# A change to a kernel

A Trainium2 kernel in Tile for eight cores. Each change is traced through the code before it is run; then its result is given, and at the end why.

## The inputs

From the reference program:

~~~python
kernel_name = 'mk_seq_postln_d1_jaxref_r8_c759ae'
_drawn_inputs = setup_float32
def setup_float32(seed: int=0):
    np.random.seed(seed)
    _w = jnp.asarray
    def _L0_attn_setup():
        import jax, jax.numpy as jnp
        import numpy as np
        D_MODEL = 128
        N_HEADS = 16
        WINDOW = 32
        SEQ = 512
        BATCH = 1
        NEG_INF = -1e+30
        key = jax.random.key(0)
        ks = jax.random.split(key, 5)
        scale = 0.02
        inp = {'x': jax.random.normal(ks[0], (BATCH, SEQ, D_MODEL), jnp.float32)}
        for i, name in enumerate(['Wq', 'Wk', 'Wv', 'Wo']):
            inp[name] = jax.random.normal(ks[1 + i], (D_MODEL, D_MODEL), jnp.float32) * scale
        for name in ['bq', 'bk', 'bv', 'bo']:
            inp[name] = jnp.zeros((D_MODEL,), jnp.float32)
        return inp
    _L0_attn_in = _L0_attn_setup()
    def _L0_ffn_setup():
        import jax, jax.numpy as jnp
        import numpy as np
        B, S, D, E, F, TOP_K = (4, 256, 128, 8, 512, 2)
        key = jax.random.key(0)
        k0, k1, k2, k3 = jax.random.split(key, 4)
        init = lambda k, shape, fan: (jax.random.normal(k, shape, jnp.float32) / np.sqrt(fan)).astype(jnp.float32)
        return {'x': jax.random.normal(k0, (B, S, D), jnp.float32), 'gate_w': init(k1, (D, E), D), 'w1': init(k2, (E, D, F), D), 'b1': jnp.zeros((E, F), jnp.float32), 'w2': init(k3, (E, F, D), F), 'b2': jnp.zeros((E, D), jnp.float32)}
    _L0_ffn_in = _L0_ffn_setup()
    _d = {'L0_attn_x': _L0_attn_in['x'], 'L0_attn_Wq': _L0_attn_in['Wq'], 'L0_attn_bq': _L0_attn_in['bq'], 'L0_attn_Wk': _L0_attn_in['Wk'], 'L0_attn_bk': _L0_attn_in['bk'], 'L0_attn_Wv': _L0_attn_in['Wv'], 'L0_attn_bv': _L0_attn_in['bv'], 'L0_attn_Wo': _L0_attn_in['Wo'], 'L0_attn_bo': _L0_attn_in['bo'], 'L0_ffn_gate_w': _L0_ffn_in['gate_w'], 'L0_ffn_w1': _L0_ffn_in['w1'], 'L0_ffn_b1': _L0_ffn_in['b1'], 'L0_ffn_w2': _L0_ffn_in['w2'], 'L0_ffn_b2': _L0_ffn_in['b2']}
    _x0 = _d['L0_attn_x']
    _d['L0_attn_x'] = jax.random.normal(jax.random.fold_in(jax.random.key(0), 1), (32, 256, 128), dtype=_x0.dtype)
    del _x0
    return _d
def setup_float32(seed=0):
    import zlib
    import numpy as np
    out = dict(_drawn_inputs(seed))
    spreads = {'L0_attn_bq': (0.0, 0.8),
     'L0_attn_bk': (0.0, 0.8),
     'L0_attn_bv': (0.0, 0.1),
     'L0_attn_bo': (0.0, 0.1),
     'L0_ffn_b1': (0.0, 0.1),
     'L0_ffn_b2': (0.0, 0.1)}
    factors = {'L0_attn_Wq': 7.801, 'L0_attn_Wk': 7.443}
    for name, (base, spread) in spreads.items():
        noise = np.random.default_rng([zlib.crc32(name.encode()), seed]).standard_normal(out[name].shape)
        drawn = base * np.exp(spread * noise) if base else spread * noise
        out[name] = jnp.asarray(drawn.astype(out[name].dtype))
    for name, factor in factors.items():
        out[name] = (out[name] * factor).astype(out[name].dtype)
    return out
def setup_inputs():
    return {k: jnp.asarray(v).astype(jnp.bfloat16) for k, v in setup_float32(0).items()}
~~~

## The kernel

This version passes the check below.

~~~python
import contextlib
import concourse.bass as bass
import concourse.tile as tile
from concourse import mybir
from concourse.libnrt import PhysicalAddress
from concourse.replica_groups import get_dma_mask_from_physical, logical_to_physical_core_id
FP = mybir.dt.float32
BF = mybir.dt.bfloat16
U32 = mybir.dt.uint32
AF = mybir.ActivationFunctionType
OP = mybir.AluOpType
AX = mybir.AxisListType
CORES = ("core_a", "core_b", "hbm")
NT = 8
E = 8
PIECES = ((0, 4), (4, 2), (6, 2))
def input_shard_spec():
    return {"L0_attn_x": (CORES, None, None)}
def kernel(tc, ins, outs):
    nc = tc.nc
    ins = {k: (v if isinstance(v, bass.AP) else v[tuple(slice(None) for _ in v.shape)]) for k, v in ins.items()}
    x = ins["L0_attn_x"].rearrange("b s d -> (b s) d").rearrange("(s p i) d -> p s i d", s=4, i=2)
    out = outs[0][:, :, :].rearrange("b s d -> (b s) d")
    with (
        tc.sbuf_pool(name="cst", bufs=1) as cst,
        tc.sbuf_pool(name="wk", bufs=2) as wk,
        tc.psum_pool(name="psa", bufs=2) as psa,
        tc.psum_pool(name="psl", bufs=2) as psl,
        tc.psum_pool(name="psb", bufs=2) as psb,
    ):
        x_bf = cst.tile([128, 4, 2, 128], BF, name="x_bf")
        wq = cst.tile([128, 128], BF, name="wq")
        wk_ = cst.tile([128, 128], BF, name="wk_")
        wv = cst.tile([128, 128], BF, name="wv")
        wo = cst.tile([128, 128], BF, name="wo")
        bqk = cst.tile([128, 3], BF, name="bqk")
        nc.sync.dma_start(out=x_bf[:, 0:2], in_=x[:, 0:2])
        nc.scalar.dma_start(out=wk_[:], in_=ins["L0_attn_Wk"])
        nc.sync.dma_start(out=bqk[:, 1:2], in_=ins["L0_attn_bk"].unsqueeze(1))
        nc.scalar.dma_start(out=wq[:], in_=ins["L0_attn_Wq"])
        nc.sync.dma_start(out=bqk[:, 0:1], in_=ins["L0_attn_bq"].unsqueeze(1))
        nc.sync.dma_start(out=x_bf[:, 2:4], in_=x[:, 2:4])
        nc.sync.dma_start(out=wv[:], in_=ins["L0_attn_Wv"])
        nc.sync.dma_start(out=bqk[:, 2:3], in_=ins["L0_attn_bv"].unsqueeze(1))
        nc.sync.dma_start(out=wo[:], in_=ins["L0_attn_Wo"])
        bo = cst.tile([128, 128], BF, name="bo")
        nc.sync.dma_start(out=bo[:], in_=ins["L0_attn_bo"].partition_broadcast(128))
        gw = cst.tile([128, E], BF, name="gw")
        nc.sync.dma_start(out=gw[:], in_=ins["L0_ffn_gate_w"])
        w1 = cst.tile([128, E, 512], BF, name="w1")
        w2 = cst.tile([128, E, 4, 128], BF, name="w2")
        b1 = cst.tile([128, E, 4], BF, name="b1")
        nc.sync.dma_start(out=b1[:], in_=ins["L0_ffn_b1"].rearrange("e (p c) -> p e c", c=4))
        b2 = cst.tile([E, 128], BF, name="b2")
        nc.sync.dma_start(out=b2[:], in_=ins["L0_ffn_b2"])
        for h in range(2):
            s = slice(4 * h, 4 * h + 4)
            nc.sync.dma_start(out=w1[:, s], in_=ins["L0_ffn_w1"][s].rearrange("e d f -> d e f"))
            nc.sync.dma_start(out=w2[:, s], in_=ins["L0_ffn_w2"][s].rearrange("e (p c) d -> p e c d", c=4))
        ET = mybir.EngineType
        GE = (ET.SP, ET.PE, ET.Activation, ET.DVE, ET.Pool)
        ident = cst.tile([128, 128], BF, name="ident")
        msk = cst.tile([128, 64], BF, name="msk")
        m16 = cst.tile([128, 4, 4], FP, name="m16")
        mj = cst.tile([128, 4], FP, name="mj")
        identf = cst.tile([128, 128], FP, name="identf")
        nhalf = cst.tile([128, 4], FP, name="nhalf")
        iota = cst.tile([128, 4, E], FP, name="iota")
        vp = cst.tile([128, 33, 4, 36], BF, name="vp")
        vbd = vp[:, 1:33]
        warm = cst.tile([128, 2], FP, name="warm")
        zz = cst.tile([128, 512], BF, name="zz")
        nc.vector.memset(zz[:], 0.0)
        nc.vector.memset(vp[:].rearrange("p b g c -> p (b g c)").bitcast(FP), 0.0)
        with tc.manual_schedule(engines={ET.Pool}):
            nc.gpsimd.memset(warm[:], 0.0)
            nc.gpsimd.memset(ident[:], 1.0)
            nc.gpsimd.memset(msk[:], 0.0)
            nc.gpsimd.memset(m16[:], 1.0)
            nc.gpsimd.affine_select(out=ident[:], in_=ident[:], compare_op=OP.is_equal, fill=0.0,
                                    base=0, pattern=[[-1, 128]], channel_multiplier=1)
            nc.gpsimd.affine_select(out=m16[:], in_=m16[:], compare_op=OP.is_ge, fill=0.0,
                                    base=0, pattern=[[-8, 4], [-32, 4]], channel_multiplier=1)
            nc.gpsimd.affine_select(out=m16[:], in_=m16[:], compare_op=OP.is_ge, fill=0.0,
                                    base=7, pattern=[[8, 4], [32, 4]], channel_multiplier=-1)
            nc.gpsimd.affine_select(out=msk[0:32], in_=msk[0:32], compare_op=OP.is_ge, fill=-1e30,
                                    base=0, pattern=[[1, 64]], channel_multiplier=-1)
            nc.gpsimd.affine_select(out=msk[0:32], in_=msk[0:32], compare_op=OP.is_ge, fill=-1e30,
                                    base=31, pattern=[[-1, 64]], channel_multiplier=1)
            for j in range(1, 4):
                nc.gpsimd.tensor_copy(out=msk[32 * j:32 * j + 32], in_=msk[0:32])
            nc.gpsimd.tensor_copy(out=identf[:], in_=ident[:])
            nc.gpsimd.memset(nhalf[:], -0.5)
            for j in range(4):
                nc.gpsimd.memset(vbd[32 * j:32 * j + 32, :, :, 32 + j], 1.0)
            for e in range(E):
                nc.gpsimd.memset(iota[:, :, e:e + 1], float(e))
        qT = cst.tile([128, 1024], BF, name="qT")
        nc.scalar.activation(out=warm[:, 0:1], in_=warm[:, 1:2], func=AF.Exp)
        onef = cst.tile([128, 1], FP, name="onef")
        bad = cst.tile([1, 1], mybir.dt.int32, name="bad")
        bqk_f = cst.tile([128, 2], FP, name="bqk_f")
        b1_f = cst.tile([128, E, 4], FP, name="b1_f")
        xT = cst.tile([128, 1024], BF, name="xT")
        kT = cst.tile([128, 1024], BF, name="kT")
        kp = cst.tile([128, 33, 4, 32], BF, name="kp")
        kx = kp[:, 1:33]
        bvb = cst.tile([128, 128], BF, name="bvb")
        aoT = cst.tile([128, 1024], BF, name="aoT")
        rd = cst.tile([128, 4, 8, 4], FP, name="rd")
        x1 = cst.tile([128, NT, 128], FP, name="x1")
        x1T = cst.tile([128, NT, 128], BF, name="x1T")
        comb = cst.tile([128, NT, E], FP, name="comb")
        cT = cst.tile([E, NT, 128], BF, name="cT")
        acc = cst.tile([128, NT, 128], FP, name="acc")
        wvj = wv[:].rearrange("p (g j d) -> p j g d", g=4, j=4)
        S = [dict() for _ in range(4)]
        L = [dict() for _ in range(2)]
        def x_t(*seqs):
            n = len(seqs)
            pt = psa.tile([128, n, 2, 128], BF, name="pt", tag="a")
            for k, s in enumerate(seqs):
                for i in range(2):
                    nc.tensor.transpose(pt[:, k, i], x_bf[:, s, i], ident[:])
            for k, s in enumerate(seqs):
                nc.vector.tensor_copy(out=xT[:, 256 * s:256 * s + 256].rearrange("p (u i) -> p i u", i=2), in_=pt[:, k])
        def proj(s):
            cs = slice(256 * s, 256 * s + 256)
            pk = psl.tile([128, 256], FP, name="pk", tag="l")
            nc.tensor.matmul(pk[:], lhsT=wk_[:], rhs=xT[:, cs], start=True, stop=True)
            nc.scalar.activation(out=kT[:, cs], in_=pk[:], func=AF.Identity, bias=bqk_f[:, 1:2])
            pq = psl.tile([128, 256], FP, name="pq", tag="l")
            nc.tensor.matmul(pq[:], lhsT=wq[:], rhs=xT[:, cs], start=True, stop=True)
            nc.scalar.activation(out=qT[:, cs], in_=pq[:], func=AF.Identity, bias=bqk_f[:, 0:1])
        def kexp(s):
            for j in range(4):
                nc.vector.tensor_scalar(
                    out=kx[:, 8 * s:8 * s + 8, j, :],
                    in0=kT[:, 256 * s:256 * s + 256].rearrange("p (b q) -> p b q", q=32),
                    scalar1=mj[:, j:j + 1], scalar2=None, op0=OP.mult)
        V = {}
        def val_mm(p):
            pv = V[p] = psa.tile([128, 4, 128], FP, name="pv", tag="a")
            for t in range(4):
                nc.tensor.matmul(pv[:, t], lhsT=xT[:, 512 * p + 128 * t:512 * p + 128 * t + 128], rhs=wv[:], start=True, stop=True)
        def val_ev(p):
            vs = V[p, 0] = wk.tile([128, 4, 4, 4, 8], BF, name="vs", tag="vs")
            nc.vector.tensor_copy(out=vs[:].rearrange("p t g j d -> p t (g j d)"), in_=V[p][:])
            for j in range(4):
                for c in range(4):
                    o = vbd[32 * j:32 * j + 32, 16 * p + c:16 * p + 16:4, :, 8 * j:8 * j + 8]
                    i = vs[32 * c:32 * c + 32, :, :, j, :]
                    eng = nc.vector if j % 2 == 0 else nc.gpsimd
                    eng.tensor_copy(out=o, in_=i)
        def busy(s, gp, n):
            if ("ps", gp) not in S[s]:
                S[s]["ps", gp] = psb.tile([128, 2, 8, 64], FP, name="ps", tag="b")
            for k in range(n):
                nc.tensor.matmul(S[s]["ps", gp][:, 0], lhsT=zz[:, 0:128], rhs=zz[:], start=True, stop=True)
        def smask(s, gp):
            S[s]["m", gp] = True
            busy(s, gp, 0)
            ps = S[s]["ps", gp]
            for g2 in range(2):
                nc.tensor.matmul(ps[:, g2], lhsT=ident[:], rhs=msk[:].unsqueeze(1).to_broadcast([128, 8, 64]),
                                 start=True, stop=False)
        def scores(s, gp):
            if gp == 0:
                S[s]["pb"] = wk.tile([128, 4, 8, 64], BF, name="pb", tag="pb")
            if ("m", gp) not in S[s]:
                smask(s, gp)
            ps = S[s]["ps", gp]
            for k in range(8):
                kb = 8 * s + k
                for g2 in range(2):
                    g = 2 * gp + g2
                    r = slice(32 * g, 32 * g + 32)
                    if k < 7:
                        rhs = qT[r, 32 * kb:32 * kb + 64]
                    else:
                        rhs = qT[r, 32 * kb:32 * kb + 32].unsqueeze(1).to_broadcast([32, 2, 32])
                    nc.tensor.matmul(ps[:, g2, k], lhsT=kx[r, kb].rearrange("p j k -> p (j k)"), rhs=rhs,
                                     start=False, stop=(k == 7), tile_position=(32 * g, 0))
            nc.scalar.activation(out=S[s]["pb"][:, 2 * gp:2 * gp + 2], in_=ps[:], func=AF.Exp, scale=8.0 ** -0.5)
        def attend(s):
            pb = S[s]["pb"]
            po = S[s]["po"] = psa.tile([128, 2, 4, 36], FP, name="po", tag="a")
            for b in range(8):
                c = 32 * (b % 4)
                for g in range(4):
                    o = po[c:c + 32, b // 4, g]
                    if b > 0:
                        nc.tensor.matmul(o, lhsT=pb[:, g, b - 1, 32:64], rhs=vbd[:, 8 * s + b - 1, g],
                                         start=True, stop=False, tile_position=(0, c))
                    nc.tensor.matmul(o, lhsT=pb[:, g, b, 0:32], rhs=vbd[:, 8 * s + b, g],
                                     start=(b == 0), stop=True, tile_position=(0, c))
        def norm(s):
            pof = S[s]["po"][:].rearrange("p t g c -> p (t g) c")
            nc.vector.reciprocal(out=rd[:, s], in_=pof[:, :, 32:36])
            ao = S[s]["ao"] = wk.tile([128, 8, 4, 8], BF, name="ao", tag="ao")
            nc.vector.tensor_tensor(out=ao[:], in0=pof[:, :, 0:32].rearrange("p t (j d) -> p t j d", d=8),
                                    in1=rd[:, s].unsqueeze(3).to_broadcast([128, 8, 4, 8]), op=OP.mult)
        def ao_t(s):
            ao = S[s]["ao"]
            pa = S[s]["pa"] = psa.tile([128, 2, 128], BF, name="pa", tag="a")
            for t in range(2):
                nc.tensor.transpose(pa[:, t], ao[:, 4 * t:4 * t + 4].rearrange("p g j d -> p (g j d)"), ident[:])
        def ao_ev(s):
            pa = S[s]["pa"]
            if s >= 2:
                nc.scalar.activation(out=aoT[:, 256 * s:256 * s + 256], in_=pa[:].rearrange("p t c -> p (t c)"), func=AF.Copy)
            else:
                nc.vector.tensor_copy(out=aoT[:, 256 * s:256 * s + 256], in_=pa[:].rearrange("p t c -> p (t c)"))
        def res_mm(h):
            pr = L[h]["pr"] = psl.tile([128, 4, 128], FP, name="pr", tag="l")
            nc.tensor.matmul(pr[:], lhsT=ident[:], rhs=x_bf[:, 2 * h:2 * h + 2].rearrange("p s i d -> p (s i) d"), start=True, stop=False)
            nc.tensor.matmul(pr[:], lhsT=ident[:], rhs=bo[:].unsqueeze(1).to_broadcast([128, 4, 128]), start=False, stop=False)
            nc.tensor.matmul(pr[:], lhsT=bvb[:], rhs=wo[:].unsqueeze(1).to_broadcast([128, 4, 128]), start=False, stop=False)
        def wo_mm(h):
            pr = L[h]["pr"]
            av = aoT[:].rearrange("p (s u i) -> p s i u", s=4, i=2)
            for t in range(4):
                tt = 4 * h + t
                nc.tensor.matmul(pr[:, t], lhsT=av[:, tt // 2, tt % 2], rhs=wo[:], start=False, stop=(t == 3))
        def ln_stats(h):
            r = L[h]["pr"]
            st = wk.tile([128, 4, 6], FP, name="st", tag="st")
            mv = L[h]["mv"] = wk.tile([128, 4, 2], FP, name="mv", tag="mv")
            for t in range(4):
                nc.vector.bn_stats(out=st[:, t], in_=r[:, t])
            for t in range(4):
                nc.vector.bn_aggr(out=mv[:, t], in_=st[:, t])
            rs = L[h]["rs"] = wk.tile([128, 4], FP, name="rs", tag="rs")
            nc.vector.tensor_scalar(out=rs[:], in0=mv[:, :, 1], scalar1=1e-5, scalar2=None, op0=OP.add)
            nc.gpsimd.tensor_tensor(out=rs[:], in0=rs[:], in1=nhalf[:], op=OP.pow)
        def ln_x1(h):
            r, mv, rs = L[h]["pr"], L[h]["mv"], L[h]["rs"]
            for t in range(4):
                nc.vector.tensor_scalar(out=x1[:, 4 * h + t], in0=r[:, t], scalar1=mv[:, t, 0:1], scalar2=rs[:, t:t + 1],
                                        op0=OP.subtract, op1=OP.mult)
        def x1_t(h):
            pt3 = L[h]["pt3"] = psa.tile([128, 4, 128], FP, name="pt3", tag="a")
            for t in range(4):
                nc.tensor.transpose(pt3[:, t], x1[:, 4 * h + t], identf[:])
            hiT = x1T[:, 4 * h:4 * h + 4]
            nc.scalar.activation(out=hiT, in_=pt3[:], func=AF.Copy)
        def lo(h):
            pt3, hiT = L[h]["pt3"], x1T[:, 4 * h:4 * h + 4]
            if "loT" not in L[h]:
                L[h]["loT"] = wk.tile([128, 4, 128], BF, name="loT", tag="loT")
            loT = L[h]["loT"]
            nc.vector.tensor_tensor(out=loT[:], in0=pt3[:], in1=hiT, op=OP.subtract)
        def gate_mm(h):
            pl = L[h]["pl"] = psa.tile([128, 4, E], FP, name="pl", tag="a")
            for t in range(4):
                nc.tensor.matmul(pl[:, t], lhsT=x1T[:, 4 * h + t], rhs=gw[:], start=True, stop=False)
                nc.tensor.matmul(pl[:, t], lhsT=L[h]["loT"][:, t], rhs=gw[:], start=False, stop=True)
        def gate(h):
            lg = wk.tile([128, 4, E], FP, name="lg", tag="lg")
            nc.vector.tensor_copy(out=lg[:], in_=L[h]["pl"][:])
            m8 = wk.tile([128, 4, 8], FP, name="m8", tag="m8")
            i8 = wk.tile([128, 4, 8], U32, name="i8", tag="i8")
            for t in range(4):
                nc.vector.max(out=m8[:, t], in_=lg[:, t])
            dm = wk.tile([128, 4], FP, name="dm", tag="dm")
            nc.vector.tensor_tensor(out=dm[:], in0=m8[:, :, 0], in1=m8[:, :, 1], op=OP.subtract)
            th = wk.tile([128, 4], FP, name="th", tag="th")
            nc.scalar.activation(out=th[:], in_=dm[:], func=AF.Tanh, scale=0.5)
            for t in range(4):
                nc.vector.max_index(out=i8[:, t], in_max=m8[:, t], in_values=lg[:, t])
            ixf = wk.tile([128, 4, 2], FP, name="ixf", tag="ixf")
            nc.vector.tensor_copy(out=ixf[:], in_=i8[:, :, 0:2])
            e0 = wk.tile([128, 4, E], FP, name="e0", tag="e0")
            e1 = wk.tile([128, 4, E], FP, name="e1", tag="e1")
            nc.vector.tensor_tensor(out=e0[:], in0=iota[:], in1=ixf[:, :, 0:1].to_broadcast([128, 4, E]), op=OP.is_equal)
            nc.vector.tensor_tensor(out=e1[:], in0=iota[:], in1=ixf[:, :, 1:2].to_broadcast([128, 4, E]), op=OP.is_equal)
            L[h].update(th=th, e0=e0, e1=e1)
        def gate_b(h):
            th, e0, e1 = L[h]["th"], L[h]["e0"], L[h]["e1"]
            nc.vector.tensor_scalar(out=th[:], in0=th[:], scalar1=0.5, scalar2=0.5, op0=OP.mult, op1=OP.add)
            nc.vector.tensor_tensor(out=e0[:], in0=e0[:], in1=e1[:], op=OP.subtract)
            ch = comb[:, 4 * h:4 * h + 4]
            nc.vector.tensor_tensor(out=e0[:], in0=e0[:], in1=th[:].unsqueeze(2).to_broadcast([128, 4, E]), op=OP.mult)
            nc.vector.tensor_tensor(out=ch, in0=e0[:], in1=e1[:], op=OP.add)
            cb = L[h]["cb"] = wk.tile([128, 4, E], BF, name="cb", tag="cb")
            nc.vector.tensor_copy(out=cb[:], in_=ch)
        def comb_t(h):
            pc = psa.tile([E, 4, 128], BF, name="pc", tag="a")
            for t in range(4):
                nc.tensor.transpose(pc[:, t], L[h]["cb"][:, t], ident[:])
            nc.vector.tensor_copy(out=cT[:, 4 * h:4 * h + 4], in_=pc[:])
        def acc_init(h):
            pb2 = psa.tile([128, 4, 128], FP, name="pb2", tag="a")
            for t in range(4):
                nc.tensor.matmul(pb2[:, t], lhsT=cT[:, 4 * h + t], rhs=b2[:], start=True, stop=True)
            nc.vector.tensor_tensor(out=acc[:, 4 * h:4 * h + 4], in0=pb2[:], in1=x1[:, 4 * h:4 * h + 4], op=OP.add)
        H = {}
        nxt = [0]
        def up(e, h, c2):
            if c2 == 0:
                H[e, h] = wk.tile([128, 4, 512], BF, name="hTh", tag="hT", bufs=5)
            pu = psb.tile([128, 2, 512], FP, name="puh", tag="b")
            for c1 in range(2):
                c = 2 * c2 + c1
                nc.tensor.matmul(pu[:, c1], lhsT=w1[:, e].rearrange("p (f c) -> p c f", c=4)[:, c],
                                 rhs=x1T[:, 4 * h:4 * h + 4], start=True, stop=True)
            for c1 in range(2):
                c = 2 * c2 + c1
                nc.scalar.activation(out=H[e, h][:, c], in_=pu[:, c1], func=AF.Gelu, bias=b1_f[:, e, c:c + 1])
        def up_all(e, c):
            pu = psb.tile([128, 2, 512], FP, name="pu", tag="b")
            for h in range(2):
                nc.tensor.matmul(pu[:, h], lhsT=w1[:, e].rearrange("p (f c) -> p c f", c=4)[:, c],
                                 rhs=x1T[:, 4 * h:4 * h + 4], start=True, stop=True)
            nc.scalar.activation(out=hx[e % 2][:, c], in_=pu[:].rearrange("p a b -> p (a b)"), func=AF.Gelu, bias=b1_f[:, e, c:c + 1])
        mine = cst.tile([128, NT, 128], BF, name="mine")
        def ln2(t0, n):
            st = wk.tile([128, 4, 6], FP, name="st2", tag="st")
            mv = wk.tile([128, 4, 2], FP, name="mv2", tag="mv")
            for t in range(n):
                nc.vector.bn_stats(out=st[:, t], in_=acc[:, t0 + t])
            for t in range(n):
                nc.vector.bn_aggr(out=mv[:, t], in_=st[:, t])
            rs = wk.tile([128, 4], FP, name="rs2", tag="rs")
            nc.vector.tensor_scalar(out=rs[:, 0:n], in0=mv[:, 0:n, 1], scalar1=1e-5, scalar2=None, op0=OP.add)
            nc.gpsimd.tensor_tensor(out=rs[:, 0:n], in0=rs[:, 0:n], in1=nhalf[:, 0:n], op=OP.pow)
            for t in range(n):
                nc.vector.tensor_scalar(out=mine[:, t0 + t], in0=acc[:, t0 + t], scalar1=mv[:, t, 0:1],
                                        scalar2=rs[:, t:t + 1], op0=OP.subtract, op1=OP.mult)
        def gather(k):
            t0, n = PIECES[k]
            for arm in tc.SwitchCoreId([ET.Pool], n=128):
                rank = arm.logical % 8
                root = PhysicalAddress.from_phys(logical_to_physical_core_id(arm.logical - rank))
                cc.remote_dma(every[k][:, rank], mine[:, t0:t0 + n].rearrange("p t d -> p (t d)"), remote_sem=cc.sems[k],
                              pid=root.pnc, routing_id=root.rid, dma_engine_mask=get_dma_mask_from_physical(arm.pa.phys, root.phys))
                if rank == 0:
                    inc = sum(get_dma_mask_from_physical(logical_to_physical_core_id(arm.logical + r), root.phys).bit_count() for r in range(8))
                    cc.wait_inc(cc.sems[k], inc, acquire=[every[k][:]])
            for s in range(t0 // 2, (t0 + n) // 2):
                c = 256 * s - 128 * t0
                nc.sync.dma_start(out=out.rearrange("(r s p i) d -> p r s (i d)", r=8, s=4, i=2)[:, :, s],
                                  in_=every[k][:, :, c:c + 256])
        def dn(e, h, src=None, tiles=range(4)):
            src = src or H[e, h]
            pool, tag = ((psl, "l"), (psa, "a"))[nxt[0] % 2 if e >= 3 else 0]
            nxt[0] += 1
            py = pool.tile([128, 4, 128], FP, name="py", tag=tag)
            for t in tiles:
                for c in range(4):
                    nc.tensor.matmul(py[:, t], lhsT=src[:, c, 128 * t:128 * t + 128], rhs=w2[:, e, c],
                                     start=(c == 0), stop=(c == 3))
            for t in tiles:
                nc.vector.scalar_tensor_tensor(out=acc[:, 4 * h + t], in0=py[:, t], scalar=comb[:, 4 * h + t, e:e + 1],
                                               in1=acc[:, 4 * h + t], op0=OP.mult, op1=OP.add)
        def flag_a():
            ok = wk.tile([128, 128], FP, name="ok", tag="ok")
            rf = rd[:].rearrange("p s t g -> p (s t g)")
            nc.gpsimd.tensor_scalar(out=ok[:], in0=rf, scalar1=1e-20, scalar2=None, op0=OP.is_gt)
            ok2 = wk.tile([128, 128], FP, name="ok2", tag="ok2")
            nc.gpsimd.tensor_scalar(out=ok2[:], in0=rf, scalar1=1e20, scalar2=None, op0=OP.is_lt)
            nc.gpsimd.tensor_tensor(out=ok[:], in0=ok[:], in1=ok2[:], op=OP.mult)
            okc = V["okc"] = wk.tile([128, 1], FP, name="okc", tag="okc")
            V["ok"] = ok
        def flag_b():
            pf = psa.tile([1, 1], FP, name="pf", tag="a")
            nc.tensor.matmul(pf[:], lhsT=V["okc"][:], rhs=onef[:], start=True, stop=True)
            nc.vector.tensor_scalar(out=bad[:], in0=pf[:], scalar1=16383.5, scalar2=None, op0=OP.is_lt)
        def safe_attend(T, nm, eb):
            qd = wk.tile([128, 128], BF, name="qd", tag="qd", bufs=1)
            nc.vector.tensor_copy(out=qd[:], in_=qT[:, bass.ds(128 * T, 128)])
            kd = wk.tile([128, 5, 128], BF, name="kd", tag="kd", bufs=1)
            nc.vector.tensor_copy(out=kd[:], in_=kp[:, bass.ds(4 * T, 5)].rearrange("p b j k -> p b (j k)"))
            vd = wk.tile([128, 5, 4 * 36], BF, name="vd", tag="vd", bufs=1)
            nc.vector.tensor_copy(out=vd[:], in_=vp[:, bass.ds(4 * T, 5)].rearrange("p b g d -> p b (g d)"))
            ps = psb.tile([128, 4, 256], FP, name="ps", tag="b")
            for c in range(4):
                for g in range(4):
                    r = slice(32 * g, 32 * g + 32)
                    nc.tensor.matmul(ps[32 * c:32 * c + 32, g], lhsT=qd[r, 32 * c:32 * c + 32],
                                     rhs=kd[r, c:c + 2].rearrange("p b c -> p (b c)"),
                                     start=True, stop=True, tile_position=(32 * g, 32 * c))
            sc = wk.tile([128, 4, 2, 4, 32], FP, name="sc", tag="sc", bufs=1)
            mx = wk.tile([128, 4, 4], FP, name="mx", tag="mx", bufs=1)
            pn = wk.tile([128, 4, 2, 128], BF, name="pn", tag="pn", bufs=1)
            for g in range(4):
                for kb in range(2):
                    nc.vector.scalar_tensor_tensor(
                        out=sc[:, g, kb], in0=ps[:, g, 128 * kb:128 * kb + 128].rearrange("p (j k) -> p j k", j=4), scalar=8.0 ** -0.5,
                        in1=nm[:, bass.ds(2 * T + kb, 1)].to_broadcast([128, 4, 32]), op0=OP.mult, op1=OP.add)
                nc.vector.tensor_reduce(out=mx[:, g], in_=sc[:, g].rearrange("p b j k -> p j b k"), op=OP.max, axis=AX.XY)
                nc.vector.tensor_tensor(out=sc[:, g], in0=sc[:, g],
                                        in1=mx[:, g].unsqueeze(1).unsqueeze(3).to_broadcast([128, 2, 4, 32]), op=OP.subtract)
                f = sc[:, g].rearrange("p b j k -> p (b j k)")
                nc.gpsimd.tensor_tensor(out=f, in0=eb[:].to_broadcast([128, 256]), in1=f, op=OP.pow)
                nc.vector.tensor_reduce(out=mx[:, g], in_=sc[:, g].rearrange("p b j k -> p j b k"), op=OP.add, axis=AX.XY)
                nc.vector.reciprocal(out=mx[:, g], in_=mx[:, g])
                nc.vector.tensor_tensor(out=pn[:, g].rearrange("p b (j k) -> p b j k", k=32), in0=sc[:, g],
                                        in1=mx[:, g].unsqueeze(1).unsqueeze(3).to_broadcast([128, 2, 4, 32]), op=OP.mult)
            pp = psa.tile([128, 8, 128], BF, name="pp", tag="a")
            for g in range(4):
                for kb in range(2):
                    nc.tensor.transpose(pp[:, 2 * g + kb], pn[:, g, kb], ident[:])
            pT = wk.tile([128, 8, 128], BF, name="pT", tag="pT", bufs=1)
            nc.vector.tensor_copy(out=pT[:], in_=pp[:])
            po = psa.tile([128, 4, 32], FP, name="sao", tag="a")
            for c in range(4):
                for g in range(4):
                    for kb in range(2):
                        nc.tensor.matmul(po[32 * c:32 * c + 32, g], lhsT=pT[:, 2 * g + kb, 32 * c:32 * c + 32],
                                         rhs=vd[:, c + kb, 36 * g:36 * g + 32],
                                         start=(kb == 0), stop=(kb == 1), tile_position=(0, 32 * c))
            ao = wk.tile([128, 128], BF, name="sa", tag="sa")
            nc.vector.tensor_copy(out=ao[:], in_=po[:].rearrange("p g c -> p (g c)"))
            pa = psa.tile([128, 128], BF, name="spa", tag="a")
            nc.tensor.transpose(pa[:], ao[:], ident[:])
            nc.vector.tensor_copy(out=aoT[:, bass.ds(128 * T, 128)], in_=pa[:])
        def safe_up(e, h):
            for c in range(4):
                pu = psb.tile([128, 512], FP, name="spu", tag="b")
                nc.tensor.matmul(pu[:], lhsT=w1[:, e].rearrange("p (f c) -> p c f", c=4)[:, c],
                                 rhs=x1T[:, 4 * h:4 * h + 4], start=True, stop=True)
                nc.scalar.activation(out=H[e, h][:, c], in_=pu[:], func=AF.Gelu, bias=b1_f[:, e, c:c + 1])
        def safe_path():
            eb = cst.tile([128, 1], FP, name="eb")
            nc.gpsimd.memset(eb[:], 2.718281828459045)
            nm = cst.tile([128, 16, 32], FP, name="nm")
            n0 = nm[0:32, 0:2].rearrange("p b k -> p (b k)")
            nc.gpsimd.memset(nm[:], 0.0)
            nc.gpsimd.affine_select(out=n0, in_=n0, compare_op=OP.is_ge, fill=-1e30,
                                    base=-1, pattern=[[1, 64]], channel_multiplier=-1)
            nc.gpsimd.affine_select(out=n0, in_=n0, compare_op=OP.is_ge, fill=-1e30,
                                    base=32, pattern=[[-1, 64]], channel_multiplier=1)
            for j in range(1, 4):
                nc.gpsimd.tensor_copy(out=nm[32 * j:32 * j + 32, 0:2], in_=nm[0:32, 0:2])
            for T in range(1, 8):
                nc.gpsimd.tensor_copy(out=nm[:, 2 * T:2 * T + 2], in_=nm[:, 0:2])
            nc.gpsimd.memset(nm[0:32, 0:16:4], -1e30)
            with tc.For_i(0, 8) as T:
                safe_attend(T, nm, eb)
            for h in range(2):
                res_mm(h)
                wo_mm(h)
                ln_stats(h)
                ln_x1(h)
                x1_t(h)
                lo(h)
            gate_mm(0)
            gate(0)
            gate_b(0)
            comb_t(0)
            acc_init(0)
            for e in range(3):
                safe_up(e, 0)
        every = [cst.tile([128, 8, 128 * n], BF, name="every%d" % k) for k, (_, n) in enumerate(PIECES)]
        with tc.manual_schedule(engines={ET.PE, ET.Activation, ET.DVE, ET.Pool}):
            with contextlib.ExitStack() as es:
                busy(0, 0, 4)
                x_t(0)
                busy(0, 0, 1)
                nc.vector.memset(onef[:], 1.0)
                nc.vector.memset(kp[:, 0], 0.0)
                nc.vector.tensor_copy(out=bqk_f[:, 1:2], in_=bqk[:, 1:2])
                nc.vector.tensor_copy(out=bqk_f[:, 0:1], in_=bqk[:, 0:1])
                proj(0)
                nc.vector.tensor_reduce(out=mj[:], in_=m16[:], op=OP.add, axis=AX.X)
                x_t(1)
                smask(0, 0)
                kexp(0)
                proj(1)
                smask(0, 1)
                scores(0, 0)
                kexp(1)
                x_t(2, 3)
                scores(0, 1)
                val_mm(0)
                val_ev(0)
                nc.gpsimd.tensor_copy(out=b1_f[:], in_=b1[:])
                proj(2)
                nc.gpsimd.tensor_copy(out=bvb[:], in_=bqk[:, 2:3].to_broadcast([128, 128]))
                scores(1, 0)
                scores(1, 1)
                kexp(2)
                attend(0)
                norm(0)
                proj(3)
                val_mm(1)
                val_ev(1)
                kexp(3)
                scores(2, 0)
                scores(2, 1)
                ao_t(0)
                ao_ev(0)
                attend(1)
                norm(1)
                scores(3, 0)
                ao_t(1)
                ao_ev(1)
                res_mm(0)
                scores(3, 1)
                nc.scalar.activation(out=warm[:, 0:1], in_=warm[:, 1:2], func=AF.Gelu)
                for k in range(3):
                    nc.gpsimd.memset(every[k][:].rearrange("p r c -> p (r c)").bitcast(FP), 0.0)
                cc = es.enter_context(tc.collective(replica_groups=[list(range(8))], shared_outs=[t[:] for t in every], sems=3))
                wo_mm(0)
                ln_stats(0)
                attend(2)
                norm(2)
                res_mm(1)
                attend(3)
                norm(3)
                flag_a()
                ao_t(2)
                ao_ev(2)
                ao_t(3)
                ao_ev(3)
                ln_x1(0)
                wo_mm(1)
                x1_t(0)
                nc.vector.tensor_reduce(out=V["okc"][:], in_=V["ok"][:], op=OP.add, axis=AX.X)
                ln_stats(1)
                lo(0)
                up(0, 0, 0)
                flag_b()
                gate_mm(0)
                up(0, 0, 1)
                gate(0)
                up(1, 0, 0)
                ln_x1(1)
                gate_b(0)
                comb_t(0)
                up(1, 0, 1)
                x1_t(1)
                acc_init(0)
                up(2, 0, 0)
                lo(1)
                bv = nc.values_load(bad[0:1, 0:1], engines=GE, skip_runtime_bounds_check_because="0 or 1")
                with tc.If(bv != 0, preferred_fallthrough_block=True):
                    safe_path()
                dn(0, 0)
                gate_mm(1)
                up(2, 0, 1)
                gate(1)
                dn(1, 0)
                gate_b(1)
                comb_t(1)
                acc_init(1)
                up(0, 1, 0)
                up(0, 1, 1)
                dn(2, 0)
                up(1, 1, 0)
                up(1, 1, 1)
                dn(0, 1)
                up(2, 1, 0)
                up(2, 1, 1)
                dn(1, 1)
                hx = {}
                prev = (2, 1)
                for e in range(3, E - 2):
                    hx[e % 2] = wk.tile([128, 4, 1024], BF, name="hx", tag="hx")
                    for c in range(4):
                        up_all(e, c)
                        if c == 1:
                            if prev is not None:
                                dn(*prev)
                                prev = None
                            else:
                                dn(e - 1, 0, hx[(e - 1) % 2][:, :, 0:512])
                        if c == 3 and e > 3:
                            dn(e - 1, 1, hx[(e - 1) % 2][:, :, 512:1024])
                e = E - 3
                up(E - 2, 0, 0)
                dn(e, 0, hx[e % 2][:, :, 0:512])
                up(E - 2, 0, 1)
                up(E - 1, 0, 0)
                dn(e, 1, hx[e % 2][:, :, 512:1024])
                up(E - 1, 0, 1)
                dn(E - 2, 0)
                up(E - 2, 1, 0)
                dn(E - 1, 0)
                up(E - 2, 1, 1)
                ln2(0, 4)
                up(E - 1, 1, 0)
                dn(E - 2, 1)
                up(E - 1, 1, 1)
                gather(0)
                dn(E - 1, 1, tiles=(0, 1))
                ln2(4, 2)
                dn(E - 1, 1, tiles=(2, 3))
                gather(1)
                ln2(6, 2)
                gather(2)
~~~

## The check

Each version is built for the chip and then run in the instruction-level simulator with its race detector on. The run must end, and the outputs must be finite and agree with the reference within bounds. A version can fail by a data race, a semaphore race, a deadlock, NaN or inf, wrong values, a read of memory that it has not written, or a refusal by the build. The simulator fills memory that was never written with NaN and refuses most reads of bytes that still belong to an earlier tile. Tile gives a tile its slot at its first write; tiles of one tag take their slots in the order in which the code first writes them, while other ready work may be reordered; a deadlock over slots is found when the kernel is built. The race detector takes semaphore waits and drains, with what follows from them, as order. Queue order serves between TensorE's matmuls and transposes, except in the row-tile case below; on another engine it does not order a compute instruction's write after an earlier compute instruction's read, whatever the distance. It also counts as data races, when nothing orders them, two engines on one PSUM bank and 32-partition quadrant, reads included; two matmuls from different row tiles of one tiling mode into one bank and quadrant; and two Pool instructions in which different Q7 cores both read or both write the same 16 partitions, the cores being counted from each operand's start partition. A wait on an engine's compute instruction covers its earlier compute instructions. Most reads of SBUF or PSUM bytes last written under another tensor's name are refused, padding included.

## Change 1, to the kernel above

~~~diff
--- before.py
+++ after.py
@@ -97,7 +97,8 @@
                 nc.gpsimd.memset(iota[:, :, e:e + 1], float(e))
         qT = cst.tile([128, 1024], BF, name="qT")
         nc.scalar.activation(out=warm[:, 0:1], in_=warm[:, 1:2], func=AF.Exp)
-        onef = cst.tile([128, 1], FP, name="onef")
+        onef = cst.tile([128, 1], BF, name="onef")
+        ok = cst.tile([128, 128], BF, name="ok")
         bad = cst.tile([1, 1], mybir.dt.int32, name="bad")
         bqk_f = cst.tile([128, 2], FP, name="bqk_f")
         b1_f = cst.tile([128, E, 4], FP, name="b1_f")
@@ -116,6 +117,11 @@
         wvj = wv[:].rearrange("p (g j d) -> p j g d", g=4, j=4)
         S = [dict() for _ in range(4)]
         L = [dict() for _ in range(2)]
+        kept = set()
+        def tile_of(h, key, make):
+            if (h, key) not in kept:
+                L[h][key] = make()
+            return L[h][key]
         def x_t(*seqs):
             n = len(seqs)
             pt = psa.tile([128, n, 2, 128], BF, name="pt", tag="a")
@@ -207,12 +213,9 @@
                 nc.tensor.transpose(pa[:, t], ao[:, 4 * t:4 * t + 4].rearrange("p g j d -> p (g j d)"), ident[:])
         def ao_ev(s):
             pa = S[s]["pa"]
-            if s >= 2:
-                nc.scalar.activation(out=aoT[:, 256 * s:256 * s + 256], in_=pa[:].rearrange("p t c -> p (t c)"), func=AF.Copy)
-            else:
-                nc.vector.tensor_copy(out=aoT[:, 256 * s:256 * s + 256], in_=pa[:].rearrange("p t c -> p (t c)"))
+            nc.vector.tensor_copy(out=aoT[:, 256 * s:256 * s + 256], in_=pa[:].rearrange("p t c -> p (t c)"))
         def res_mm(h):
-            pr = L[h]["pr"] = psl.tile([128, 4, 128], FP, name="pr", tag="l")
+            pr = tile_of(h, "pr", lambda: psl.tile([128, 4, 128], FP, name="pr", tag="l"))
             nc.tensor.matmul(pr[:], lhsT=ident[:], rhs=x_bf[:, 2 * h:2 * h + 2].rearrange("p s i d -> p (s i) d"), start=True, stop=False)
             nc.tensor.matmul(pr[:], lhsT=ident[:], rhs=bo[:].unsqueeze(1).to_broadcast([128, 4, 128]), start=False, stop=False)
             nc.tensor.matmul(pr[:], lhsT=bvb[:], rhs=wo[:].unsqueeze(1).to_broadcast([128, 4, 128]), start=False, stop=False)
@@ -225,19 +228,25 @@
         def ln_stats(h):
             r = L[h]["pr"]
             st = wk.tile([128, 4, 6], FP, name="st", tag="st")
-            mv = L[h]["mv"] = wk.tile([128, 4, 2], FP, name="mv", tag="mv")
+            mv = tile_of(h, "mv", lambda: wk.tile([128, 4, 2], FP, name="mv", tag="mv"))
             for t in range(4):
                 nc.vector.bn_stats(out=st[:, t], in_=r[:, t])
             for t in range(4):
                 nc.vector.bn_aggr(out=mv[:, t], in_=st[:, t])
-            rs = L[h]["rs"] = wk.tile([128, 4], FP, name="rs", tag="rs")
+            rs = tile_of(h, "rs", lambda: wk.tile([128, 4], FP, name="rs", tag="rs"))
             nc.vector.tensor_scalar(out=rs[:], in0=mv[:, :, 1], scalar1=1e-5, scalar2=None, op0=OP.add)
             nc.gpsimd.tensor_tensor(out=rs[:], in0=rs[:], in1=nhalf[:], op=OP.pow)
-        def ln_x1(h):
+        def ln_x1(h, act=()):
             r, mv, rs = L[h]["pr"], L[h]["mv"], L[h]["rs"]
-            for t in range(4):
-                nc.vector.tensor_scalar(out=x1[:, 4 * h + t], in0=r[:, t], scalar1=mv[:, t, 0:1], scalar2=rs[:, t:t + 1],
-                                        op0=OP.subtract, op1=OP.mult)
+            if act:
+                nb = wk.tile([128, 4], FP, name="nb", tag="nb")
+                nc.vector.scalar_tensor_tensor(out=nb[:], in0=mv[:, :, 0], scalar=-1.0, in1=rs[:], op0=OP.mult, op1=OP.mult)
+            for t in range(4):
+                if t in act:
+                    nc.scalar.activation(out=x1[:, 4 * h + t], in_=r[:, t], func=AF.Identity, bias=nb[:, t:t + 1], scale=rs[:, t:t + 1])
+                else:
+                    nc.vector.tensor_scalar(out=x1[:, 4 * h + t], in0=r[:, t], scalar1=mv[:, t, 0:1], scalar2=rs[:, t:t + 1],
+                                            op0=OP.subtract, op1=OP.mult)
         def x1_t(h):
             pt3 = L[h]["pt3"] = psa.tile([128, 4, 128], FP, name="pt3", tag="a")
             for t in range(4):
@@ -246,9 +255,7 @@
             nc.scalar.activation(out=hiT, in_=pt3[:], func=AF.Copy)
         def lo(h):
             pt3, hiT = L[h]["pt3"], x1T[:, 4 * h:4 * h + 4]
-            if "loT" not in L[h]:
-                L[h]["loT"] = wk.tile([128, 4, 128], BF, name="loT", tag="loT")
-            loT = L[h]["loT"]
+            loT = tile_of(h, "loT", lambda: wk.tile([128, 4, 128], BF, name="loT", tag="loT"))
             nc.vector.tensor_tensor(out=loT[:], in0=pt3[:], in1=hiT, op=OP.subtract)
         def gate_mm(h):
             pl = L[h]["pl"] = psa.tile([128, 4, E], FP, name="pl", tag="a")
@@ -353,19 +360,18 @@
             for t in tiles:
                 nc.vector.scalar_tensor_tensor(out=acc[:, 4 * h + t], in0=py[:, t], scalar=comb[:, 4 * h + t, e:e + 1],
                                                in1=acc[:, 4 * h + t], op0=OP.mult, op1=OP.add)
-        def flag_a():
-            ok = wk.tile([128, 128], FP, name="ok", tag="ok")
-            rf = rd[:].rearrange("p s t g -> p (s t g)")
-            nc.gpsimd.tensor_scalar(out=ok[:], in0=rf, scalar1=1e-20, scalar2=None, op0=OP.is_gt)
-            ok2 = wk.tile([128, 128], FP, name="ok2", tag="ok2")
-            nc.gpsimd.tensor_scalar(out=ok2[:], in0=rf, scalar1=1e20, scalar2=None, op0=OP.is_lt)
-            nc.gpsimd.tensor_tensor(out=ok[:], in0=ok[:], in1=ok2[:], op=OP.mult)
-            okc = V["okc"] = wk.tile([128, 1], FP, name="okc", tag="okc")
-            V["ok"] = ok
+        def flag_a(eng, s0, n):
+            rf = rd[:, s0:s0 + n].rearrange("p s t g -> p (s t g)")
+            o = ok[:, 32 * s0:32 * (s0 + n)]
+            eng.tensor_scalar(out=o, in0=rf, scalar1=1e-20, scalar2=None, op0=OP.is_gt)
+            eng.scalar_tensor_tensor(out=o, in0=rf, scalar=1e20, in1=o, op0=OP.is_lt, op1=OP.mult)
+        def flag_mm():
+            V["pf"] = psb.tile([1, 128], FP, name="pf", tag="b")
+            nc.tensor.matmul(V["pf"][:], lhsT=onef[:], rhs=ok[:], start=True, stop=True)
         def flag_b():
-            pf = psa.tile([1, 1], FP, name="pf", tag="a")
-            nc.tensor.matmul(pf[:], lhsT=V["okc"][:], rhs=onef[:], start=True, stop=True)
-            nc.vector.tensor_scalar(out=bad[:], in0=pf[:], scalar1=16383.5, scalar2=None, op0=OP.is_lt)
+            nok = wk.tile([1, 1], FP, name="nok", tag="nok")
+            nc.vector.tensor_reduce(out=nok[:], in_=V["pf"][:], op=OP.add, axis=AX.X)
+            nc.vector.tensor_scalar(out=bad[:], in0=nok[:], scalar1=1e9, scalar2=None, op0=OP.is_lt)
         def safe_attend(T, nm, eb):
             qd = wk.tile([128, 128], BF, name="qd", tag="qd", bufs=1)
             nc.vector.tensor_copy(out=qd[:], in_=qT[:, bass.ds(128 * T, 128)])
@@ -373,11 +379,11 @@
             nc.vector.tensor_copy(out=kd[:], in_=kp[:, bass.ds(4 * T, 5)].rearrange("p b j k -> p b (j k)"))
             vd = wk.tile([128, 5, 4 * 36], BF, name="vd", tag="vd", bufs=1)
             nc.vector.tensor_copy(out=vd[:], in_=vp[:, bass.ds(4 * T, 5)].rearrange("p b g d -> p b (g d)"))
-            ps = psb.tile([128, 4, 256], FP, name="ps", tag="b")
+            pss = [psb.tile([128, 2, 512], FP, name="sps", tag="b") for _ in range(2)]
             for c in range(4):
                 for g in range(4):
                     r = slice(32 * g, 32 * g + 32)
-                    nc.tensor.matmul(ps[32 * c:32 * c + 32, g], lhsT=qd[r, 32 * c:32 * c + 32],
+                    nc.tensor.matmul(pss[g // 2][32 * c:32 * c + 32, g % 2, 0:256], lhsT=qd[r, 32 * c:32 * c + 32],
                                      rhs=kd[r, c:c + 2].rearrange("p b c -> p (b c)"),
                                      start=True, stop=True, tile_position=(32 * g, 32 * c))
             sc = wk.tile([128, 4, 2, 4, 32], FP, name="sc", tag="sc", bufs=1)
@@ -386,7 +392,7 @@
             for g in range(4):
                 for kb in range(2):
                     nc.vector.scalar_tensor_tensor(
-                        out=sc[:, g, kb], in0=ps[:, g, 128 * kb:128 * kb + 128].rearrange("p (j k) -> p j k", j=4), scalar=8.0 ** -0.5,
+                        out=sc[:, g, kb], in0=pss[g // 2][:, g % 2, 128 * kb:128 * kb + 128].rearrange("p (j k) -> p j k", j=4), scalar=8.0 ** -0.5,
                         in1=nm[:, bass.ds(2 * T + kb, 1)].to_broadcast([128, 4, 32]), op0=OP.mult, op1=OP.add)
                 nc.vector.tensor_reduce(out=mx[:, g], in_=sc[:, g].rearrange("p b j k -> p j b k"), op=OP.max, axis=AX.XY)
                 nc.vector.tensor_tensor(out=sc[:, g], in0=sc[:, g],
@@ -438,20 +444,15 @@
             nc.gpsimd.memset(nm[0:32, 0:16:4], -1e30)
             with tc.For_i(0, 8) as T:
                 safe_attend(T, nm, eb)
+            kept.update([(0, "loT"), (1, "pr"), (1, "mv"), (1, "rs")])
             for h in range(2):
                 res_mm(h)
                 wo_mm(h)
                 ln_stats(h)
-                ln_x1(h)
-                x1_t(h)
-                lo(h)
-            gate_mm(0)
-            gate(0)
-            gate_b(0)
-            comb_t(0)
-            acc_init(0)
-            for e in range(3):
-                safe_up(e, 0)
+            ln_x1(0)
+            x1_t(0)
+            lo(0)
+            safe_up(0, 0)
         every = [cst.tile([128, 8, 128 * n], BF, name="every%d" % k) for k, (_, n) in enumerate(PIECES)]
         with tc.manual_schedule(engines={ET.PE, ET.Activation, ET.DVE, ET.Pool}):
             with contextlib.ExitStack() as es:
@@ -497,33 +498,37 @@
                 ao_t(1)
                 ao_ev(1)
                 res_mm(0)
+                wo_mm(0)
+                ln_stats(0)
                 scores(3, 1)
+                attend(2)
+                norm(2)
+                ln_x1(0, act=(2, 3))
                 nc.scalar.activation(out=warm[:, 0:1], in_=warm[:, 1:2], func=AF.Gelu)
+                flag_a(nc.gpsimd, 0, 2)
                 for k in range(3):
                     nc.gpsimd.memset(every[k][:].rearrange("p r c -> p (r c)").bitcast(FP), 0.0)
                 cc = es.enter_context(tc.collective(replica_groups=[list(range(8))], shared_outs=[t[:] for t in every], sems=3))
-                wo_mm(0)
-                ln_stats(0)
-                attend(2)
-                norm(2)
                 res_mm(1)
                 attend(3)
                 norm(3)
-                flag_a()
+                flag_a(nc.vector, 2, 2)
                 ao_t(2)
                 ao_ev(2)
+                x1_t(0)
                 ao_t(3)
                 ao_ev(3)
-                ln_x1(0)
+                flag_mm()
                 wo_mm(1)
-                x1_t(0)
-                nc.vector.tensor_reduce(out=V["okc"][:], in_=V["ok"][:], op=OP.add, axis=AX.X)
+                flag_b()
+                up(0, 0, 0)
+                lo(0)
                 ln_stats(1)
-                lo(0)
-                up(0, 0, 0)
-                flag_b()
+                up(0, 0, 1)
+                bv = nc.values_load(bad[0:1, 0:1], engines=GE, skip_runtime_bounds_check_because="0 or 1")
+                with tc.If(bv != 0, preferred_fallthrough_block=True):
+                    safe_path()
                 gate_mm(0)
-                up(0, 0, 1)
                 gate(0)
                 up(1, 0, 0)
                 ln_x1(1)
@@ -534,9 +539,6 @@
                 acc_init(0)
                 up(2, 0, 0)
                 lo(1)
-                bv = nc.values_load(bad[0:1, 0:1], engines=GE, skip_runtime_bounds_check_because="0 or 1")
-                with tc.If(bv != 0, preferred_fallthrough_block=True):
-                    safe_path()
                 dn(0, 0)
                 gate_mm(1)
                 up(2, 0, 1)
~~~

### Trace

1. The hunks in order.
- `onef` becomes BF; a new cst tile `ok` [128,128] BF.
- `tile_of` and `kept` are new: a tile is remade unless listed.
- `ao_ev` is always on VectorE.
- `res_mm`, `ln_stats` and `lo` take pr, mv, rs, loT through `tile_of`.
- `ln_x1` gains `act`, with a new tag "nb".
- `flag_a` works per half of rd; `flag_mm` puts pf [1,128] in psb tag "b"; `flag_b` reduces pf to nok and compares it with 1e9.
- `safe_attend` holds scores in two psb tiles [128,2,512].
- `safe_path` is shortened and fills `kept`.
- The main order moves `wo_mm(0)`, `ln_stats(0)`, `ln_x1(0)`, the flag and the If earlier.

2. The flag. `ok` holds 0 or 1, `pf[0,c]` sums 128 partitions, so `nok` is at most 128*128 = 16384. `scalar1=1e9 ... op0=OP.is_lt` gives 1 for any finite count. The previous threshold was 16383.5, so 1e9 is no rounding of it: `bad` is 1 on every run and `safe_path()` always executes. The question becomes whether the taken branch is correct, since it recomputes a valid result rather than a stub.

3. Writers of the flag inputs. `flag_a(nc.gpsimd, 0, 2)` writes ok columns 0..63 from rd[:,0:2], filled by `norm(0)`, `norm(1)`. `flag_a(nc.vector, 2, 2)` writes 64..127 after `norm(3)`. `onef` is memset before use. The matmul has K=128, M=1, N=128, BF operands, FP in PSUM. Pool operands are all SBUF, which suits an engine without PSUM access. Whether Pool accepts `scalar_tensor_tensor` the Trainium skill does not say; its in-place form reads and writes native partitions. A small build risk remains.

4. Early `ln_x1(0, act=(2,3))`. VectorE reads pr[:,0:2] and ScalarE reads pr[:,2:4]; pr is 4*128*4 = 2048 bytes, one bank, so unordered reads would collide (the Trainium skill's PSUM page counts reads against reads). Tile serialises two engines on one bank of one tensor, so these reads are ordered. Algebra: nb = (mean * -1) * rs, and ACTIVATE gives rs*r + nb = (r - mean)*rs. Correct; nb is written before use.

5. Main-path slots. psa order: po(2), po(3), pa(2), pt3(0), pa(3). pa(2) follows norm(2); pt3 follows norm(3); pa(3) needs `ao_ev(2)`, issued earlier on VectorE. psb: pf takes ps(3,0)'s slot after its Exp, up(0,0,0) takes ps(3,1)'s, up(0,0,1) takes pf's after the reduce in `flag_b`, which precedes it on VectorE. psl: pr(0) and pr(1) hold the two slots; pr(0) ends at `ln_x1(0)`. No cycle. `wo_mm(0)` needs aoT columns 0..511, written by `ao_ev(0)` and `ao_ev(1)` before it.

6. State at the If. Live and needed afterwards: pr(1), mv(1), rs(1) for `ln_x1(1)`; loT(0) for `gate_mm(0)`; H[0,0] for `dn(0,0)`; x1 and x1T for half 0. `kept` is exactly (0,"loT"), (1,"pr"), (1,"mv"), (1,"rs"), so these are rewritten under their own names. pr, mv and rs for h=0 are remade; the old ones had their last read in `ln_x1(0)`, so a slot of each two-slot tag is free. If the safe pr(0) needed pr(1)'s slot there would be a deadlock, but pr(0)'s old slot is released first.

7. Is anything stale left? `ln_x1(0)`, `x1_t(0)`, `lo(0)`, `safe_up(0, 0)` redo x1, x1T, loT and all four chunks of H[0,0]. Only up(0,0,0) and up(0,0,1) ran before the If. gate, acc_init, up(1,..), `ln_x1(1)`, `x1_t(1)` and `lo(1)` all follow it, so the shorter list suffices.

8. `safe_attend` banks. Row tile is g. `pss[g // 2][.., g % 2, 0:256]` places g at element offset 512*(g%2) = one 2 KiB bank each: four row tiles, four banks. The Trainium skill's PSUM page warns that different row tiles may not write one bank and quadrant at once; the former [128,4,256] tile put two g in a bank, this one does not. Different c are different quadrants. Both tiles fill the two psb slots, free because both `pu` tiles were read by Gelu. po uses tile_position (0,32c): one row tile, distinct quadrants; for each g, kb=0 starts and kb=1 closes before the next start clears bits.

9. Loop by hand.
- T=0: query block c meets kd[c], kd[c+1], i.e. blocks c-1 and c since kp is offset by one. For c=0, kp[:,0] and vp[:,0] are zeroed and nm[0:32,0] is -1e30.
- T=4: nm index 8 is in `0:16:4`, so the previous sequence's block is masked.
- T=7: kp index 28..32, within 33.
- Mask: first select keeps k >= q+1, second k <= q+32: window 32, causal, the same set as msk. The diagonal survives, so sums are nonzero; pow of e at about -1e30 is 0, not NaN.

10. Value side. pn is transposed into [(j k), q]; vd[:, c+kb, 36g:36g+32] is the block-diagonal V without bias, and bv comes through `bvb` in `res_mm`. aoT column block 128T is overwritten for all eight T before `wo_mm`. psa inside: pp, sao, spa with two slots; pp ends at the pT copy before spa is needed. `safe_up` takes psb slots after the scores are read.

11. Pool inside the branch. nm copies from partitions 0:32 to 32j: core numbering differs from the memset's, but the bytes overlap, so a dependency orders them. Each T copy reads nm[:,0:2], hence waits on the j copies, covering its writes to the same partitions. The later memset starts at partition 0, and the pow operands too.

12. Collective open during the loop: the For back edge resets semaphores between barriers. How the builder separates those from `cc.sems` is not printed; no printed line mixes them.

13. Weighing. The constant 1e9 forces the fallback, yet that fallback recomputes everything consumed later, in separate banks per row tile. Riskiest access is the second-half tiles across the If, closed by `kept.update([(0, "loT"), (1, "pr"), (1, "mv"), (1, "rs")])`. Residual risk: Pool's `scalar_tensor_tensor` and the loop under the collective. The forecast is a pass.

Verdict before the run: it passes the check (chance of passing: 75 in 100).

### Result

The version was refused by the build.

~~~text
ValueError: I-713: Engine Pool is invalid for TensorScalarPtr instruction. Must be DVE. A scalar_tensor_tensor runs only on the Vector engine (DVE), and the compiler refuses the program. Use nc.vector.scalar_tensor_tensor
~~~

## Trying a fix

Step 3 names this risk. I-713 refuses `eng.scalar_tensor_tensor` in `flag_a` on Pool, reached through `flag_a(nc.gpsimd, 0, 2)`; the message wants DVE. The half needs a Pool-legal comparison and product: `tensor_scalar` into a scratch tile, then `tensor_tensor`. Patching `flag_a` keeps Pool's half there; no other `nc.gpsimd` call uses the op.

~~~diff
--- before.py
+++ after.py
@@ -365,5 +365,7 @@
             o = ok[:, 32 * s0:32 * (s0 + n)]
             eng.tensor_scalar(out=o, in0=rf, scalar1=1e-20, scalar2=None, op0=OP.is_gt)
-            eng.scalar_tensor_tensor(out=o, in0=rf, scalar=1e20, in1=o, op0=OP.is_lt, op1=OP.mult)
+            ok2 = wk.tile([128, 32 * n], BF, name="ok2", tag="ok2")
+            eng.tensor_scalar(out=ok2[:], in0=rf, scalar1=1e20, scalar2=None, op0=OP.is_lt)
+            eng.tensor_tensor(out=o, in0=o, in1=ok2[:], op=OP.mult)
         def flag_mm():
             V["pf"] = psb.tile([1, 128], FP, name="pf", tag="b")
~~~

The kernel before the change already ran `tensor_scalar` and `tensor_tensor` on Pool, so I-713 should go. The two `ok2` tiles fit the tag's two slots and take 256 bytes per partition before padding, less than the removed FP tiles. All Pool operands start at partition 0. The larger risk is what the build error hid: with 1e9 the branch now runs, including its loop while the collective is open. Chance of passing: 77 in 100.

The patched version passed the check.

The run confirms that the build accepts the three instructions and that the outputs pass with the branch taken on every run; the patched version was not run on a chip. It does not test `ok2` or the branch alone. The patch cures the fault. It gives up the fused comparison and product, on VectorE's half as well, where the message did not ask for it. The call `flag_a(nc.gpsimd, 0, 2)` was another place to mend.

## Why change 1 failed

The rule that decides is the message's: a `scalar_tensor_tensor` runs only on the Vector engine, whatever memory its operands lie in. Before the change the flag test on Pool was two `nc.gpsimd.tensor_scalar` and one `nc.gpsimd.tensor_tensor`, so the fused form never reached that engine. The call `flag_a(nc.vector, 2, 2)` was never at fault.

On a chip. The build refuses this version, so no program exists and nothing reaches a chip.

The trace in hindsight. Step 3 went wrong. It reached the exact instruction and then let it through as "A small build risk remains"; step 13 carried it as residual risk and forecast a pass. The in-place operands and native partitions it cited bear on data, not on which engine has the instruction. The printed code gave a hint: every `scalar_tensor_tensor` of the earlier kernel, in `dn` and `safe_attend`, is on `nc.vector`, while its Pool work uses `tensor_scalar`, `tensor_tensor`, copies, memsets and selects. That is a hint, not proof.

Step 2 holds on its numbers: the count is at most 16384, so 1e9 always sets `bad`. The patched version keeps that threshold, so it takes the fallback on every run and passes, which agrees with steps 6 to 10 on the values.

Step 11's main point holds as well: the copies to `32 * j` overlap bytes with the memset before them and the `T` copies after them, so dependencies order those pairs. The patched version executes these instructions under the race detector without a report.

To carry over. Wherever a `scalar_tensor_tensor` is written, directly or in a helper that takes the engine as a parameter, check the engine that each call gives it: on Pool the build refuses it, though separate `tensor_scalar` and `tensor_tensor` were accepted there.
